# A change to a kernel

A Trainium2 kernel in raw Bass. Each change is traced through the code before it is run; then its result is given, and at the end why.

## The inputs

From the reference program:

~~~python
kernel_name = 'mk_xattn_ffn_d2_seqx_r8_d1ad93'
~~~

The reference program's inputs, by name, type and shape:

~~~text
x: float32 [4, 256, 256]
ctx_1024: float32 [4, 256, 128]
mask_BxS2_bf1: bool [4, 256]
L0_xattn_in_proj_w: float32 [256, 128]
L0_xattn_conv_w: float32 [256, 4]
L0_xattn_conv_b: float32 [256]
L0_xattn_x_proj_w: float32 [40, 256]
L0_xattn_dt_proj_w: float32 [256, 8]
L0_xattn_dt_proj_b: float32 [256]
L0_xattn_A_log: float32 [256, 16]
L0_xattn_D: float32 [256]
L0_ffn_gate_w: float32 [32, 256]
L0_ffn_w_gate_proj: float32 [32, 96, 256]
L0_ffn_w_up_proj: float32 [32, 96, 256]
L0_ffn_w_down_proj: float32 [32, 256, 96]
L1_xattn_Wq: float32 [256, 2048]
L1_xattn_Wk: float32 [128, 1024]
L1_xattn_Wv: float32 [128, 1024]
L1_xattn_Wo: float32 [2048, 256]
L1_ffn_centroids: float32 [16, 256]
L1_ffn_gate_bias: float32 [16]
L1_ffn_wg_s: float32 [256, 256]
L1_ffn_wu_s: float32 [256, 256]
L1_ffn_wd_s: float32 [256, 256]
L1_ffn_wg: float32 [16, 256, 128]
L1_ffn_wu: float32 [16, 256, 128]
L1_ffn_wd: float32 [16, 128, 256]
~~~

## The kernel

This version passes the check below. Parts that the changes do not touch are left out, as marked.

~~~python
from contextlib import ExitStack
import concourse.bass as bass
from concourse import mybir
F32 = mybir.dt.float32
F32R = mybir.dt.float32r
U8 = mybir.dt.uint8
ALU = mybir.AluOpType
ACT = mybir.ActivationFunctionType
AX_X = mybir.AxisListType.X
P = 128
BATCHES, SEQ, WIDTH = 4, 256, 256
TOKENS = BATCHES * SEQ
CHUNKS = TOKENS // P
HALVES = 2
HT = TOKENS // HALVES
HC = CHUNKS // HALVES
# ... lines 17 to 22 left out
E1, I1, TOP1 = 16, 128, 2
# ... lines 24 to 28 left out
HEADS, KV_HEADS, HD = 16, 8, 128
GROUP = HEADS // KV_HEADS
SCALE = float(HD) ** -0.5
# ... lines 32 to 35 left out
PIECE = 3 * WIDTH
WO_PIECE = GROUP * WIDTH
# ... lines 38 to 44 left out
EARLY_ROUTES = 2
LOG_CAP = 60.0
FOLD_RAW = 5
I32 = mybir.dt.int32
# ... lines 49 to 55 stand in the diff
    def __call__(self, name):
        if name not in self.made:
            self.made[name] = self.stack.enter_context(self.nc.semaphore(name))
# ... lines 59 to 61 left out
        self.engine, self.sem, self.passed = engine, sem, {}
    def wait_ge(self, name, count):
        if count > self.passed.get(name, 0):
            self.engine.wait_ge(self.sem(name), count)
            self.passed[name] = count
class Chain:
    def __init__(self, waits, name):
        self.waits, self.name, self.count = waits, name, 0
    def step(self, instruction):
        self.count += 1
        instruction.then_inc(self.waits.sem(self.name), 1)
    def settle(self):
        self.waits.wait_ge(self.name, self.count)
def product3(e, out, w_hi, w_lo, m_hi, m_lo, first, last):
    e.matmul(out, w_hi, m_hi, start=first, stop=False)
    e.matmul(out, w_hi, m_lo, start=False, stop=False)
    return e.matmul(out, w_lo, m_hi, start=False, stop=last)
def build(nc, x, ctx_t, key_mask, in_proj_t, ssm_small, x_proj_t, dt_proj_t, gate_t, centroids_t, gate_bias,
          ffn0_w, attn_proj_w, attn_out_w, ffn1_w, out):
    stack = ExitStack()
    with stack:
        sem = Signals(nc, stack)
        top, region_of = [(nc.sbuf_base + 63) // 64 * 64], {}
        def place(name, shape, dtype=F32):
            size = 1
            for n in shape[1:]:
                size *= n
            size *= 1 if dtype == U8 else 4
            t = nc.alloc_sbuf_tensor_at(name, shape, dtype, offset=top[0])
            region_of[name] = top[0]
            top[0] += (size + 31) // 32 * 32
            return t
        def split_pair(name, shape):
            return (place(name + "_hi", shape, F32R), place(name + "_lo", shape, F32R))
        identity = place("identity", [P, P])
        x_tok = place("x_tok", [P, CHUNKS, WIDTH])
# ... lines 98 to 112 left out
        mean_var = [place(f"mean_var{h}", [P, HC, 2]) for h in range(HALVES)]
# ... lines 114 to 116 left out
        x_norm = place("x_norm", [P, HC, ROW])
# ... lines 118 to 174 left out
        for i, parts in enumerate((("u_sb", "delta"), ("delta_u", "z_gate"))):
            pair = []
# ... lines 177 to 209 left out
        ends = place("ends", [P, TOP1 + 1, HC])
        slot_of_token = [place(f"slot_of_token{h}", [P, TOP1, HC], I32) for h in range(HALVES)]
        blocks_of = place("blocks_of", [P, E1])
        base_of = place("base_of", [P, E1])
        numbers = place("numbers", [P, BLOCKS])
        compared = place("compared", [P, 8, E1])
        begun = place("begun", [P, BLOCKS])
        expert_of = [place(f"expert_of{h}", [P, BLOCKS], I32) for h in range(HALVES)]
# ... lines 218 to 220 left out
        slot_numbers = place("slot_numbers", [P, BLOCKS])
        assert top[0] <= region_of["small_sb"]
        top[0] = attention_end
        slots_in = [place(f"slots_in{i}", [P, 2, ROW]) for i in range(3)]
        assert top[0] <= region_of["experts"]
        top[0] = region_of["ctx_hi"]
        slots_gate = [place(f"slots_gate{i}", [P, 2, I1]) for i in range(2)]
        slots_hid = [place(f"slots_hid{i}", [P, 2, I1]) for i in range(2)]
        hid_t = [place(f"hid_t{i}", [P, 2 * P]) for i in range(2)]
# ... lines 230 to 239 stand in the diff
        banks = stack.enter_context(nc.psum_tensor("bank", [P, 8, 512], F32))
        bank = [banks[:, i, :] for i in range(8)]
        decay_bank = [banks[:, 2 + EH * i:2 + EH * (i + 1), :] for i in range(2)]
        bc_dram = nc.dram_tensor("bc_scratch", (2 * DS, TOKENS), F32).ap()
# ... lines 244 to 251 stand in the diff
            return src.partition_broadcast(p).rearrange("p a n -> p (a n)")
        conv_w = [small_sb[:, :, j] for j in range(DC)]
        conv_b, skip_d, dt_bias = (small_sb[:, :, DC + j] for j in range(3))
        a_log = small_sb[:, :, DC + 3:]
        groups = [(h, kv) for h in range(HALVES) for kv in range(KV_HEADS)]
        heads = [(h, kv, q, b) for h, kv in groups for q in range(GROUP) for b in range(HB)]
        GROUPS, HEAD_UNITS = len(groups), len(heads)
        units0 = [(c, h) for h in range(HALVES) for c in range(FFN0_CHUNKS)]
        units1 = [(c, h) for h in range(HALVES) for c in range(SHARED_CHUNKS)]
        U0, U1 = len(units0), len(units1)
        units = [(0, c, h) for c, h in units0] + [(1, c, h) for c, h in units1]
        routed = [layer == 0 for layer, c, _ in units]
        muls = [sum(routed[:u + 1]) for u in range(len(units))]
        pieces, piece_freed, piece_of, out_piece = [], [], {}, {}
        for u in range(U0):
            piece_of[u] = len(pieces)
            pieces.append(ffn0_w[units0[u][0]])
            piece_freed.append(("down", u + 1))
# ... lines 270 to 282 left out
        for u in range(U0, U0 + U1):
            _, c, h = units[u]
            piece_of[u] = FFN1_PIECES + c
            if h == 0:
                pieces.append(ffn1_w[c])
                piece_freed.append(("down", u + SHARED_CHUNKS + 1))
        PIECES = len(pieces)
        def slot_of(p):
            n = p - WHOLE
            return (n + SPLIT) % (SPLIT + MORE_SPLIT) if n < WIDE_PIECES else (n - WIDE_PIECES) % SPLIT
        split_slot = [slot_of(p) for p in range(PIECES)]
# ... lines 294 to 302 left out
        split_in0.update({u: u + 2 for u in range(FFN0_CHUNKS, U0)})
        split_in_attention = {1: U0 + 2, 2: U0 + 3, 3: U0 + 4, 4: U0 + 5}
# ... lines 305 to 312 stand in the diff
        def half_and_pair(r):
            return divmod(r, PAIRS)
        def blocks_in(r):
            return min(2, BLOCKS - 2 * (r % PAIRS))
        def rows_of(dram, r):
            h, pair = half_and_pair(r)
# ... lines 319 to 327 stand in the diff
            return min(u for u, (n, _, h) in enumerate(units) if (n, h) == (layer, half))
        def ffn0_segments(c):
# ... lines 330 to 338 left out
        for u in range(len(units)):
            if routed[u]:
# ... lines 341 to 343 left out
        routed_units = [u for u in range(len(units)) if routed[u]]
# ... lines 345 to 348 left out
        def finished(k):
            if k in (4, 5):
                return "down", last_of(0, half_of(k)) + 1
            if k in (6, 7):
                return "out", HEADS * (half_of(k) + 1)
            return "down", last_of(1, half_of(k)) + 1
# ... lines 355 to 358 left out
        def added(k, pair):
            return "added", 2 * (k - 4) + pair + 1
        def acc_ready(k, pair):
            if k == 4:
                return "acc_ready", pair + 1
# ... lines 364 to 370 stand in the diff
        SCALAR_NORMS = (3, 4, 5, 6)
        bank_of = {}
# ... lines 373 to 386 left out
        def _(e):
# ... lines 388 to 446 left out
            def turn_acc(k, pair, ring=(0, 1)):
                at.wait_ge("acc_copy", 2)
                ps = misc(("acc", k, pair), added(k, pair), ring)
                for j in range(2):
                    tok = slice((2 * pair + j) * P, (2 * pair + j + 1) * P)
                    for w in range(WH):
                        last = e.transpose(ps[:, j * WIDTH + w * P:j * WIDTH + (w + 1) * P], acc_sb[:, w, tok],
                                           identity[:, :])
                last.then_inc(sem("acc_ready"), 1)
            def add_products(k, rows_hi, rows_lo, hi, lo, first, final):
                for pair in range(HC // 2):
                    b = acc_banks(k)[pair]
                    ps = take(b, added(k, pair)) if first else bank[b]
                    for j in range(2):
                        tok = slice((2 * pair + j) * P, (2 * pair + j + 1) * P)
                        last = product3(e, ps[:, j * WIDTH:(j + 1) * WIDTH], rows_hi[:, tok], rows_lo[:, tok],
                                        hi, lo, first and j == 0, final and j == 1)
                    if final and pair == 0:
                        last.then_inc(sem("acc_ready"), 1)
                return last
            def turn_x(k, w, ring=(0, 1)):
# ... lines 468 to 474 stand in the diff
                at.wait_ge("ld_late", 64)
                ps = misc(("logits", 0), ("route_t", 1), (2, 3))
# ... lines 477 to 517 left out
            def down_whole(u):
                first = u == first_of(0, 0)
# ... lines 520 to 526 left out
                last.then_inc(sem("down"), 1)
# ... lines 528 to 545 left out
            def down(u):
                layer, c, half = units[u]
                if whole(u):
                    down_whole(u)
                    return
                first, final = u == first_of(layer, half), u == last_of(layer, half)
                hi, lo = w_split[split_slot[piece_of[u]]]
                s_hi, s_lo = hidden_split[u % 3]
                at.wait_ge("hid_lo", nth_pair(u))
                k = sums_of(layer, half)
                if k == 4:
                    for w in range(WH):
                        cut = slice(2 * WIDTH + w * P, 2 * WIDTH + (w + 1) * P)
                        last = product3(e, bank[acc_banks(k)[w]][:, :], hi[:, cut], lo[:, cut], s_hi[:, :], s_lo[:, :],
                                        False, final)
                else:
                    last = add_products(k, s_hi, s_lo, hi[:, 2 * WIDTH:], lo[:, 2 * WIDTH:], first, final)
                last.then_inc(sem("down"), 1)
# ... lines 564 to 709 left out
            def head_output(i):
                half, kv, q, b = heads[i]
                g, j = i // (GROUP * HB), i // HB
                at.wait_ge("ctx_tok_lo", HALVES)
# ... lines 714 to 721 left out
            def project_out(i):
# ... lines 723 to 730 left out
                first, final = (kv, q) == (0, 0), (kv, q) == (KV_HEADS - 1, GROUP - 1)
                cut = slice(q * WIDTH, (q + 1) * WIDTH)
                add_products(6 + half, h_hi, h_lo, hi[:, cut], lo[:, cut], first, final).then_inc(sem("out"), 1)
            expert = {}
            def find_experts(r):
                if r >= ROUNDS:
                    return
                h, pair = half_and_pair(r)
                at.wait_ge("expert_of", h + 1)
                for j in range(blocks_in(r)):
                    expert[r, j] = e.value_load(expert_of[h][0:1, 2 * pair + j:2 * pair + j + 1],
                                                min_val=0, max_val=E1 - 1)
            def turn_slots(r):
                if r >= ROUNDS:
                    return
                n = blocks_in(r)
                at.wait_ge(f"ld_slots{r % 3}", 16 * (r // 3 + 1))
                ps = take(0, ("slots_t", r + 1))
# ... lines 749 to 755 stand in the diff
                at.wait_ge("slots_t", r + 1)
                ps = take(4 + r % 2, ("slots_hid", r + 1))
                for j in range(blocks_in(r)):
                    for w in range(WH):
                        last = e.matmul(ps[:, j * WIDTH:(j + 1) * WIDTH].rearrange("p (k i) -> p k i", k=2),
                                        slots_t[r % 2][:, w, j * P:(j + 1) * P],
                                        experts[:, bass.ds(expert[r, j] * 3, 2), w * P:(w + 1) * P],
                                        start=w == 0, stop=w == WH - 1)
                last.then_inc(sem("slots_gate_up"), 1)
            def turn_hid(r):
                if not 0 <= r < ROUNDS:
# ... lines 767 to 769 left out
                for j in range(blocks_in(r)):
                    last = e.transpose(ps[:, j * P:(j + 1) * P], slots_hid[r % 2][:, j, :], identity[:, :])
                last.then_inc(sem("hid_turn"), 1)
            def down_slots(r):
                if not 0 <= r < ROUNDS:
# ... lines 775 to 815 left out
            for r in range(1, ROUNDS + 2):
# ... lines 817 to 819 left out
                if 1 < r < ROUNDS:
# ... lines 821 to 829 left out
                    transition(7, 8, routing)
                if r == 5:
                    transition(7, 11, routing)
# ... lines 833 to 843 stand in the diff
        @block.scalar
        def _(e):
            at = Waits(e, sem)
            def copy(out, source, name):
                e.activation(out, source, ACT.Copy).then_inc(sem(name), 1)
            def first_tap(h, c):
                at.wait_ge("proj_in", 2 * h + c + 1)
                e.activation(u_sb[:, h, c, :], bank[2 + 2 * h + c][:, :], ACT.Copy,
# ... lines 852 to 856 left out
            def move_x_dbl(h):
                at.wait_ge("x_dbl", h + 1)
                copy(x_dbl[:, h * HT:(h + 1) * HT], bank[6][0:DR + 2 * DS, :], "x_dbl_sb")
# ... lines 860 to 893 left out
            def make_skip(h):
                at.wait_ge("conv", 2 * HALVES)
# ... lines 896 to 901 left out
            def round_weights(p):
# ... lines 903 to 909 left out
                elif split_before[p] is None:
                    at.wait_ge("down", 1 + max(w for w in range(WHOLE) if w % WHOLE_SLOTS // 2 == split_slot[p]))
# ... lines 912 to 947 left out
            def normalise_x(k, chunks=range(HC)):
                h = half_of(k)
# ... lines 950 to 956 stand in the diff
            def transition(k, step):
                if step == 0:
# ... lines 959 to 970 left out
            def activate_gate(u):
                at.wait_ge("gate", u + 1)
# ... lines 973 to 976 left out
            def round_hidden(u):
# ... lines 978 to 980 left out
                at.wait_ge("down", u - 2)
# ... lines 982 to 1115 left out
            for i in range(HEAD_UNITS + 4):
# ... lines 1117 to 1134 left out
                if HEAD_UNITS // 2 + 10 <= i <= HEAD_UNITS // 2 + 12:
                    transition(6, i - HEAD_UNITS // 2 - 5)
                if i == HEAD_UNITS // 2 + 14:
                    raise_logits(6)
                if i == HEAD_UNITS:
                    copy_slots(0)
                if i == HEAD_UNITS + 1:
                    activate_slots(0)
                    copy_slots(1)
                if i == HEAD_UNITS + 2:
                    copy_slots(2)
                    activate_slots(1)
            for r in range(1, ROUNDS + 2):
# ... lines 1148 to 1152 left out
                if r == 3:
                    transition(7, 5)
                    transition(7, 6)
# ... lines 1156 to 1164 stand in the diff
                        activate_gate(u)
                    if "up" in sides:
                        round_hidden(u)
            activate_gate(U0 + 2)
            round_hidden(U0 + 2)
            activate_gate(U0 + 3)
            round_hidden(U0 + 3)
        @block.vector
        def _(e):
# ... lines 1174 to 1179 left out
            def convolve(h, c):
# ... lines 1181 to 1184 left out
                for back in range(1, DC):
                    late = out[:, :, back:]
                    last = e.scalar_tensor_tensor(out=late, in0=x_in[:, :, :SEQ - back],
                                                  scalar=conv_w[DC - 1 - back][:, c:c + 1], in1=late,
                                                  op0=ALU.mult, op1=ALU.add)
                    if back < DC - 1:
                        own.step(last)
                        own.settle()
                last.then_inc(sem("conv"), 1)
            def chunk_stats(h, j):
                own.step(e.bn_stats(stats[h][:, j, :], x_tok[:, h * HC + j, :]))
            def find_variance(h):
                own.settle()
                for j in range(HC):
                    own.step(e.bn_aggr(mean_var[h][:, j, :], stats[h][:, j, :]))
                own.settle()
                e.tensor_scalar(rstd[h][:, :], mean_var[h][:, :, 1], LN_EPS, None, ALU.add).then_inc(sem("var"), 1)
            def normalise_x(k):
                at.wait_ge("x_turn", 2 * (k - 2))
                own.settle()
                h = half_of(k)
                at.wait_ge("rstd", k + 1)
# ... lines 1207 to 1213 stand in the diff
                h = half_of(k)
                at.wait_ge("rstd", k + 1)
                at.wait_ge("x_norm", k - 2)
                e.scalar_tensor_tensor(out=x_shift[:, :], in0=mean_var[h][:, :, 0], scalar=-1.0, in1=rstd[h][:, :],
                                       op0=ALU.mult, op1=ALU.mult).then_inc(sem("shift"), 1)
            def find_z_shift(h):
                at.wait_ge("rstd", h + 1)
                e.scalar_tensor_tensor(out=z_shift[:, h * HC:(h + 1) * HC], in0=mean_var[h][:, :, 0], scalar=-1.0,
                                       in1=rstd[h][:, :], op0=ALU.mult, op1=ALU.mult).then_inc(sem("shift"), 1)
            def make_delta_u(h):
# ... lines 1224 to 1228 left out
                for c in range(EH):
                    at.wait_ge("delta", 2 * h + c + 1)
                    at.wait_ge("u", 2 * h + c + 1)
                    e.tensor_tensor(delta_u[:, h, c, :], delta[:, h, c, :], u_sb[:, h, c, :],
                                    ALU.mult).then_inc(sem("delta_u"), 1)
            def scan_drive(h, n):
# ... lines 1235 to 1237 left out
                at.wait_ge("conv", 2 * HALVES)
# ... lines 1239 to 1241 left out
                e.tensor_tensor(drive[i % 2][:, :, :], delta_u[:, h, :, :],
                                b_rows[i % 3][:, :].unsqueeze(1).broadcast_to([P, EH, HT]),
                                ALU.mult).then_inc(sem("drive"), 1)
            def scan_state(h, n):
# ... lines 1246 to 1250 left out
                e.tensor_tensor_scan(flat2(state[i % 2][:, :, :]), flat2(factor[:, :, :]),
                                     flat2(drive[i % 2][:, :, :]), 0.0, ALU.mult, ALU.add).then_inc(sem("state"), 1)
            def scan_read(h, n):
# ... lines 1254 to 1259 left out
                e.tensor_tensor(read_out[n % 4][:, :, :], state[i % 2][:, :, :],
                                c_rows[i % 3][:, :].unsqueeze(1).broadcast_to([P, EH, HT]),
                                ALU.mult).then_inc(sem("read"), 1)
            def gate_y(h):
                at.wait_ge("y_sum", (h + 1) * (DS + 1))
                for b in range(HB):
                    at.wait_ge("z_gate", h * HB + b + 1)
                    t = h * HC + 2 * b
                    e.tensor_tensor(bank[b][:, :], bank[b][:, :], z_gate[:, t:t + 2, :].rearrange("p t w -> p (t w)"),
                                    ALU.mult).then_inc(sem("y_gated"), 1)
            def add_to_x(t, b, name, count):
                two = x_tok[:, t:t + 2, :].rearrange("p t w -> p (t w)")
                e.tensor_tensor(two, two, bank[b][:, :], ALU.add).then_inc(sem(name), 1)
# ... lines 1273 to 1303 left out
            def weigh_eight(k):
# ... lines 1305 to 1313 left out
                e.tensor_tensor(route_w[:, :, :], route_w[:, :, :],
                                route_sum[:, :].unsqueeze(2).broadcast_to([P, HC, E0]),
                                ALU.mult).then_inc(sem("route_w"), 1)
            def bound_logits(k):
# ... lines 1318 to 1322 left out
                e.scalar_tensor_tensor(out=route_a[:, 1, :, 0:E1], in0=route_a[:, 0, :, 0:E1], scalar=2.0, in1=turned,
                                       op0=ALU.mult, op1=ALU.subtract).then_inc(sem("shifted"), 1)
            def divide_affinity(k):
# ... lines 1326 to 1332 left out
                e.tensor_tensor(logits[:, :, 0:E1], route_a[:, 0, :, 0:E1], rest,
                                ALU.mult).then_inc(sem("affinity"), 1)
# ... lines 1335 to 1369 left out
            def weigh_two(k):
# ... lines 1371 to 1373 left out
                e.tensor_tensor(route_w[:, :, 0:E1], route_w[:, :, 0:E1],
                                route_sum[:, :].unsqueeze(2).broadcast_to([P, HC, E1]),
                                ALU.mult).then_inc(sem("route_w"), 1)
            def count_blocks(k):
# ... lines 1378 to 1382 left out
                for more in range(2, HT // P):
                    own.settle()
                    own.step(e.scalar_tensor_tensor(out=blocks_of[:, :], in0=counts, scalar=float(more * P),
                                                    in1=blocks_of[:, :], op0=ALU.is_gt, op1=ALU.add))
                own.settle()
                own.step(e.tensor_tensor_scan(base_of[:, :], every[:, 0:E1], blocks_of[:, :], 0.0, ALU.mult, ALU.add))
            def find_places(k):
                r = router_of(k)
                ps = bank[bank_of["places", r]]
                own.settle()
                own.step(e.tensor_tensor(base_of[:, :], base_of[:, :], blocks_of[:, :], ALU.subtract))
                own.settle()
                e.scalar_tensor_tensor(out=place_of[:, :, :], in0=base_of[:, :].unsqueeze(1).broadcast_to([P, HC, E1]),
                                       scalar=float(P), in1=ps[:, 0:HC * E1].rearrange("p (j n) -> p j n", j=HC),
                                       op0=ALU.mult, op1=ALU.add).then_inc(sem("base"), 1)
                at.wait_ge("base", r - 1)
                own.step(e.scalar_tensor_tensor(out=place_of[:, :, :], in0=place_of[:, :, :], scalar=1.0,
                                                in1=sel[:, :, :], op0=ALU.add, op1=ALU.mult))
            def find_slots(k):
                r, h = router_of(k), half_of(k)
                own.settle()
                own.step(e.tensor_reduce(ends[:, 0, :], place_of[:, :, :], AX_X, ALU.max))
                own.step(e.tensor_reduce(ends[:, 2, :], place_of[:, :, :], AX_X, ALU.add))
                own.settle()
                own.step(e.tensor_tensor(ends[:, 1, :], ends[:, 2, :], ends[:, 0, :], ALU.subtract))
                own.settle()
                e.tensor_scalar(slot_of_token[h][:, :, :], ends[:, 0:TOP1, :], -1.0, None,
                                ALU.add).then_inc(sem("slot_of"), 1)
            def find_expert_of(k, parts=range(0, BLOCKS, 8)):
                r, h = router_of(k), half_of(k)
                own.settle()
                for b in parts:
                    n = min(8, BLOCKS - b)
                    own.step(e.tensor_tensor(compared[:, 0:n, :],
                                             numbers[:, b:b + n].unsqueeze(2).broadcast_to([P, n, E1]),
                                             base_of[:, :].unsqueeze(1).broadcast_to([P, n, E1]), ALU.is_gt))
                    own.settle()
                    own.step(e.tensor_reduce(begun[:, b:b + n], compared[:, 0:n, :], AX_X, ALU.add))
                    own.settle()
                if parts[-1] + 8 < BLOCKS:
                    return
                e.tensor_scalar(expert_of[h][:, :], begun[:, :], -1.0, None, ALU.add).then_inc(sem("expert_of"), 1)
            def find_weights(k, choices=range(TOP1)):
                h = half_of(k)
                own.settle()
                at.wait_ge("route_w", router_of(k) + 1)
                for m in choices:
                    own.step(e.tensor_tensor(chosen[:, :, :], place_of[:, :, :],
                                             ends[:, m, :].unsqueeze(2).broadcast_to([P, HC, E1]), ALU.is_equal))
                    own.settle()
                    own.step(e.tensor_tensor(chosen[:, :, :], chosen[:, :, :], route_w[:, :, 0:E1], ALU.mult))
# ... lines 1434 to 1444 left out
            def add_acc(k, pair):
                at.wait_ge(*acc_ready(k, pair))
                if k == 8:
                    at.wait_ge("routed", TOP1 * HC)
                if k == 9:
                    at.wait_ge("routed", TOP1 * HC + 2 * pair + 2)
                add_to_x(half_of(k) * HC + 2 * pair, bank_of["acc", k, pair] if k == 4 else acc_banks(k)[pair],
                         *added(k, pair))
                if k == 4:
                    pair_stats(k, pair)
# ... lines 1455 to 1483 left out
            def multiply_hidden(u):
                at.wait_ge("silu", u + 1)
                at.wait_ge("up", u + 1)
                g, h = gated[u % 2][:, :], bank[gate_up_banks(u)[1]][:, :]
                if whole(u):
                    e.tensor_tensor(h, g, h, ALU.mult).then_inc(sem("mul"), 1)
                    at.wait_ge("mul", muls[u])
                    if u < EARLY_ROUTES:
                        at.wait_ge("early_route", u + 1)
                    else:
                        at.wait_ge(f"ld_route{route_slot[u]}", route_landed[u])
                    at.wait_ge("down", u - 2)
                    e.tensor_tensor(hidden_whole[u % 3][:, :], h, route_bc[route_slot[u]][:, :],
                                    ALU.mult).then_inc(sem("hid"), 1)
                elif routed[u]:
                    e.tensor_tensor(h, g, h, ALU.mult).then_inc(sem("mul"), 1)
                    at.wait_ge("mul", muls[u])
                    at.wait_ge(f"ld_route{route_slot[u]}", route_landed[u])
                    e.tensor_tensor(h, h, route_bc[route_slot[u]][:, :], ALU.mult).then_inc(sem("hid"), 1)
                else:
                    e.scalar_tensor_tensor(out=h, in0=g, scalar=SHARED_RATIO, in1=h, op0=ALU.mult,
                                           op1=ALU.mult).then_inc(sem("hid"), 1)
            def rest_hidden(u):
                if whole(u):
                    return
                hi, lo = hidden_split[u % 3]
                at.wait_ge("hid_hi", nth_pair(u))
                split_rest(lo[:, :], bank[gate_up_banks(u)[1]][:, :], hi[:, :], "hid_lo")
# ... lines 1512 to 1519 left out
            at.wait_ge("conv", 2 * HALVES)
# ... lines 1521 to 1527 left out
            e.tensor_scalar(decay[:, :, :], decay[:, :, :], -1.0, None, ALU.mult).then_inc(sem("decay_ready"), 1)
# ... lines 1529 to 1557 left out
            for u in range(U0):
# ... lines 1559 to 1565 left out
                if u == U0 - 8:
                    at.wait_ge("ld_late", 64)
                    e.tensor_scalar(mask_bias[:, :, :], mask_u8[:, :, :], 1.0, -MASKED, ALU.subtract,
                                    ALU.mult).then_inc(sem("mask_bias"), 1)
# ... lines 1570 to 1622 left out
            def multiply_slots(r):
                if r >= ROUNDS:
                    return
                n = blocks_in(r)
                at.wait_ge("slots_silu", r + 1)
                at.wait_ge("hid_turn", r - 1)
                e.tensor_tensor(slots_hid[r % 2][:, 0:n, :], slots_gate[r % 2][:, 0:n, :],
                                bank[4 + r % 2][:, :].rearrange("p (j k i) -> p j k i", j=2, k=2)[:, 0:n, 1, :],
                                ALU.mult).then_inc(sem("slots_hid"), 1)
            def copy_hid(r):
                if not 0 <= r < ROUNDS:
                    return
                n = blocks_in(r) * P
# ... lines 1636 to 1638 left out
            def keep_slots(r):
                if not 0 <= r < ROUNDS:
                    return
# ... lines 1642 to 1659 stand in the diff
                        at.wait_ge("routed", h * HC * TOP1 + j + 1)
                    e.scalar_tensor_tensor(out=x_tok[:, h * HC + j, :], in0=back[:, m * HC + j, :],
                                           scalar=weight_of[h][:, m, j:j + 1], in1=x_tok[:, h * HC + j, :],
                                           op0=ALU.mult, op1=ALU.add).then_inc(sem("routed"), 1)
            def route_first_half(i):
                if i == 4:
                    add_acc(6, 0)
                    add_acc(6, 1)
# ... lines 1668 to 1702 left out
            for i in range(2, HEAD_UNITS + 4):
# ... lines 1704 to 1707 left out
                route_first_half(i - HEAD_UNITS // 2)
                if i < HEAD_UNITS:
                    invert_sum(i)
                if 0 <= i - 3 < HEAD_UNITS:
# ... lines 1712 to 1714 left out
                if i < HEAD_UNITS and i % HB == 0:
                    rest_projected(i // (GROUP * HB) + 1, i // HB % GROUP)
                if i == 3:
                    add_acc(5, 0)
                    add_acc(5, 1)
# ... lines 1720 to 1723 left out
                if i == 11:
                    find_x_shift(5)
                if i in (13, 15):
# ... lines 1727 to 1732 stand in the diff
                if r == 5:
                    transition(7, 9)
                    transition(7, 10)
# ... lines 1736 to 1739 left out
                find_rows(r + 1)
# ... lines 1741 to 1751 left out
                    transition(7, 13)
                if r == 10:
                    find_weights(7)
# ... lines 1755 to 1772 stand in the diff
            own = Chain(at, "gpsimd_chain")
            def scale_norm(h, count):
                at.wait_ge("consts", 3)
# ... lines 1776 to 1785 left out
            e.memset(identity[:, :], 0.0).then_inc(sem("consts"), 1)
            at.wait_ge("consts", 1)
            e.affine_select(out=identity[:, :], in_=identity[:, :], compare_op=ALU.not_equal, fill=1.0, base=0,
                            pattern=[[-1, P]], channel_multiplier=1).then_inc(sem("consts"), 1)
# ... lines 1790 to 1793 left out
            e.affine_select(out=route_pick[:, :], in_=route_pick[:, :], compare_op=ALU.is_ge, fill=0.0, base=0,
                            pattern=[[1, EARLY_ROUTES * P]], channel_multiplier=-I0).then_inc(sem("consts"), 1)
            at.wait_ge("consts", 6)
            e.affine_select(out=route_pick[:, :], in_=route_pick[:, :], compare_op=ALU.is_ge, fill=0.0, base=I0 - 1,
                            pattern=[[-1, EARLY_ROUTES * P]], channel_multiplier=I0).then_inc(sem("consts"), 1)
# ... lines 1799 to 1806 left out
            def scan_drive(h, n):
# ... lines 1808 to 1813 left out
                e.tensor_tensor(drive[i % 2][:, :, :], delta_u[:, h, :, :],
                                b_rows[i % 3][:, :].unsqueeze(1).broadcast_to([P, EH, HT]),
                                ALU.mult).then_inc(sem("drive"), 1)
# ... lines 1817 to 1826 left out
            def make_sort_consts():
                at.wait_ge("up", WHOLE)
# ... lines 1829 to 1831 left out
                at.wait_ge("consts", 15)
                e.affine_select(out=earlier[:, :], in_=earlier[:, :], compare_op=ALU.is_ge, fill=0.0, base=-1,
# ... lines 1834 to 1841 stand in the diff
                m, j = divmod(i, HC)
# ... lines 1843 to 1864 stand in the diff
                    make_sort_consts()
                if u in split_in0:
                    rest_weights(split_in0[u])
                if u == FFN0_CHUNKS + 4:
                    scale_norm(0, 5)
                if u == U0 - 8:
# ... lines 1871 to 1875 left out
            def normalise(i):
# ... lines 1877 to 1880 left out
                own.step(e.tensor_tensor(row_scale[i % 3][:, :], row_scale[i % 3][:, :],
                                         any_valid[:, t:t + 1].broadcast_to([P, 2]), ALU.mult))
                own.settle()
                e.tensor_tensor(probs[i % 3][:, :, :], probs[i % 3][:, :, :],
                                row_scale[i % 3][:, :].unsqueeze(2).broadcast_to([P, 2, SEQ]),
                                ALU.mult).then_inc(sem("normed"), 1)
            for i in range(HEAD_UNITS + 4):
                if i < HEAD_UNITS:
# ... lines 1889 to 1893 left out
                if i == HEAD_UNITS // 2 + 7:
                    scale_norm(0, 7)
                if 0 <= i - HEAD_UNITS // 2 - 21 < TOP1 * HC:
# ... lines 1897 to 1911 stand in the diff
            at = Waits(e, sem)
            def load(dst, src, name):
                e.dma_start(dst, src).then_inc(sem(name), 16)
            def fetch(p):
                if p >= PIECES:
                    return
                if p < WHOLE:
                    at.wait_ge("down", p - WHOLE_SLOTS + 1)
# ... lines 1920 to 1922 left out
                    load(w_whole[p % WHOLE_SLOTS][:, :], pieces[p], f"ld_whole{p % WHOLE_SLOTS}")
                    return
                at.wait_ge("w_lo", nth_split(p) - RAW)
                if U0 <= p < FFN1_PIECES:
# ... lines 1927 to 1929 left out
                load(w_raw[r][:, 0:pieces[p].shape[-1]], pieces[p], f"ld_raw{r}")
# ... lines 1931 to 1974 left out
            def store_out(k, pair):
                t = half_of(k) * HC + 2 * pair
                at.wait_ge("added", 2 * (k - 4) + pair + 1)
                at.wait_ge("routed", (k - 8) * TOP1 * HC + HC + 2 * pair + 2)
                e.dma_start(out_dram[:, t:t + 2, :], x_tok[:, t:t + 2, :]).then_inc(sem("out_stored"), 16)
# ... lines 1980 to 2030 left out
            for u in range(U0):
# ... lines 2032 to 2041 left out
            def clear_slots(h):
                at.wait_ge("consts", 13)
                e.dma_start(slots_dram[h].rearrange("(b p) w -> p b w", p=P),
                            nothing[:, :].unsqueeze(1).broadcast_to([P, BLOCKS, ROW])).then_inc(sem("cleared"), 16)
            def load_expert(x):
                at.wait_ge("y_added", 2 * HALVES)
                load(experts[:, 3 * x:3 * x + 3, :].rearrange("p k n -> p (k n)"), ffn1_w[SHARED_CHUNKS + x], "ld_experts")
            def load_slots(r):
                if r >= ROUNDS:
# ... lines 2051 to 2065 stand in the diff
                if i == 2:
                    clear_slots(0)
                if i == 6:
                    clear_slots(1)
                if i in EXPERT_LOADS:
                    load_expert(EXPERT_LOADS[i])
            for r in range(3):
# ... lines 2073 to 2087 stand in the diff
            at.wait_ge("bc_stored", 16 * HALVES)
            for i in range(2):
                at.wait_ge(f"fold_stored{i}", 16 * KV_HEADS // 2)
            at.wait_ge("route_stored", 16 * HALVES)
            at.wait_ge("out_stored", 16 * CHUNKS // 2)
def kernel(**inputs):
# ... lines 2094 to 2099 left out
    def ffn_chunks(gate, up, down):
        n = gate.shape[1] // P
        sides = [wide(w).reshape(P, WH, n, P).transpose(2, 0, 1, 3).reshape(n, P, WIDTH) for w in (gate, up)]
        return np.concatenate([*sides, down.reshape(n, P, WIDTH)], axis=2)
# ... lines 2104 to 2106 left out
    ffn1_routed = ffn_chunks(a["L1_ffn_wg"].transpose(1, 0, 2).reshape(WIDTH, E1 * I1),
# ... lines 2108 to 2141 left out
~~~

## The check

Each version is built for the chip and then run in the instruction-level simulator with its race detector on. The run must end, and the outputs must be finite and agree with the reference within bounds. A version can fail by a data race, a semaphore race, a deadlock, NaN or inf, wrong values, a read of memory that it has not written, or a refusal by the build. The simulator fills memory that was never written with NaN and refuses most reads of bytes that still belong to an earlier tile.

## Change 1, to the kernel above

~~~diff
--- before.py
+++ after.py
@@ -49,7 +49,8 @@
 BLOCKS = HT * TOP1 // P + E1 - 1
 PAIRS = (BLOCKS + 1) // 2
 ROUNDS = HALVES * PAIRS
-ROW = WIDTH + 1
+ROW = WIDTH + 2
+OUTS = 6
 class Signals:
     def __init__(self, nc, stack):
         self.nc, self.stack, self.made = nc, stack, {}
@@ -230,10 +231,10 @@
         assert top[0] <= region_of["mask_bias"]
         top[0] = region_of["mask_bias"]
         slots_t = [place(f"slots_t{i}", [P, WH, 2 * P]) for i in range(2)]
-        slots_out = [place(f"slots_out{i}", [P, 2, WIDTH]) for i in range(3)]
+        slots_out = [place(f"slots_out{i}", [P, 2, WIDTH]) for i in range(OUTS)]
         back = place("back", [P, TOP1 * HC, WIDTH])
-        x_again = place("x_again", [P, HC, ROW])
-        row_of_slot = place("row_of_slot", [P, PAIRS, 2], I32)
+        row_of_slot = place("row_of_slot", [P, ROUNDS, 2], I32)
+        row_found = place("row_found", [P, 2])
         assert top[0] <= attention_end
         top[0] = max(attention_end, experts_end)
         assert max(scan_end, top[0]) <= nc.sbuf_usable_end, (scan_end, top[0], nc.sbuf_usable_end)
@@ -244,8 +245,7 @@
         fold_dram = nc.dram_tensor("fold_scratch", (KV_HEADS, P, 2 * WO_PIECE), F32).ap()
         route_dram = [nc.dram_tensor(f"route_scratch{h}", (E0, HT), F32).ap() for h in range(HALVES)]
         slots_dram = [nc.dram_tensor(f"slots_scratch{h}", (BLOCKS * P, ROW), F32).ap() for h in range(HALVES)]
-        outs_dram = [nc.dram_tensor("outs_scratch", (BLOCKS * P, WIDTH), F32).ap()]
-        back_dram = nc.dram_tensor("back_scratch", (BLOCKS * P + TOP1 * HT, WIDTH), F32).ap()
+        back_dram = [nc.dram_tensor(f"back_scratch{h}", (BLOCKS * P + TOP1 * HT, WIDTH), F32).ap() for h in range(HALVES)]
         x_dram = x.rearrange("b (c p) w -> p (b c) w", p=P)
         out_dram = out.rearrange("b (c p) w -> p (b c) w", p=P)
         def rows(src, p):
@@ -305,8 +305,7 @@
         split_in_attention.update({4 * m + 3 + k: U0 + 4 + 2 * m + k for m in range(1, GROUPS) for k in range(2)})
         split_in_attention = {i: p for i, p in split_in_attention.items() if p < FFN1_PIECES}
         assert sorted([0, 1, 2, 3, *split_in0.values(), *split_in_attention.values()]) == list(range(FFN1_PIECES))
-        FILLED = {PAIRS - 6: (U0, ("gate",)), PAIRS - 5: (U0, ("up",)), PAIRS - 3: (U0 + 1, ("gate",)),
-                  PAIRS - 2: (U0 + 1, ("up",))}
+        FILLED = {PAIRS - 6: (U0, ("gate",)), PAIRS - 5: (U0, ("up",)), ROUNDS + 1: (U0 + 1, ("gate", "up"))}
         EXPERT_LOADS = {8 + 2 * x: x for x in range(E1)}
         def out_bank(r):
             return 3 if r % 2 == 1 and 9 <= r <= ROUNDS - 2 else 2
@@ -319,9 +318,7 @@
             n = blocks_in(r)
             return dram[h][2 * pair * P:(2 * pair + n) * P, :].rearrange("(j p) w -> p j w", p=P)
         def outs_left(r):
-            if r < PAIRS + 3:
-                return f"outs_stored{r % 3}", 16 * (r // 3)
-            return f"outs_sent{r % 3}", 16 * sum(blocks_in(n) for n in range(PAIRS + r % 3, r, 3))
+            return f"outs_sent{r % OUTS}", 16 * sum(blocks_in(n) for n in range(r % OUTS, r, OUTS))
         def last_of(layer, half):
             return max(u for u, (n, _, h) in enumerate(units) if (n, h) == (layer, half))
         def first_of(layer, half):
@@ -364,7 +361,7 @@
             return ("acc_ready", k - 2) if pair == 0 else finished(k)
         def gate_up_banks(u):
             if u >= U0:
-                return ((3, 3), (3, 3), (3, 7), (4, 5))[u - U0]
+                return ((3, 3), (4, 5), (3, 7), (4, 5))[u - U0]
             return 4 + 2 * (u % 2), 5 + 2 * (u % 2)
         def router_of(k):
             return {2: 0, 3: 1, 6: 2, 7: 3}[k]
@@ -468,7 +465,7 @@
                 at.wait_ge("x_norm", k - 1)
                 ps = misc(("xt", k, w), ("xt_lo", 2 * (k - 2) + w + 1), ring)
                 for j in range(HC):
-                    last = e.transpose(ps[:, j * P:(j + 1) * P], x_norm[:, j, w * P:(w + 1) * P], identity[:, :])
+                    last = e.transpose(ps[:, j * P:(j + 1) * P], x_norm[:, j, 1 + w * P:1 + (w + 1) * P], identity[:, :])
                 last.then_inc(sem("x_turn"), 1)
             def route_logits_whole():
                 at.wait_ge("xt_whole", WH)
@@ -749,7 +746,7 @@
                 for j in range(n):
                     for w in range(WH):
                         last = e.transpose(ps[:, (w * 2 + j) * P:(w * 2 + j + 1) * P],
-                                           slots_in[r % 3][:, j, w * P:(w + 1) * P], identity[:, :])
+                                           slots_in[r % 3][:, j, 1 + w * P:1 + (w + 1) * P], identity[:, :])
                 last.then_inc(sem("slots_turn"), 1)
             def gate_up_slots(r):
                 at.wait_ge("ld_experts", 16 * E1)
@@ -833,11 +830,10 @@
                 if r in FILLED:
                     u, sides = FILLED[r]
                     gate_up(u, sides)
-                if r == PAIRS - 3:
+                if r == PAIRS - 2:
                     down(U0)
-                if r == PAIRS:
-                    down(U0 + 1)
             gate_up(U0 + 2)
+            down(U0 + 1)
             gate_up(U0 + 3)
             down(U0 + 2)
             down(U0 + 3)
@@ -950,7 +946,7 @@
                 at.wait_ge("shift", HALVES + SCALAR_NORMS.index(k) + 1)
                 at.wait_ge("x_turn", 2 * (k - 2))
                 for j in chunks:
-                    last = e.activation(x_norm[:, j, 0:WIDTH], x_tok[:, h * HC + j, :], ACT.Identity,
+                    last = e.activation(x_norm[:, j, 1:1 + WIDTH], x_tok[:, h * HC + j, :], ACT.Identity,
                                         bias=x_shift[:, j:j + 1], scale=rstd[h][:, j:j + 1])
                 if chunks[-1] == HC - 1:
                     last.then_inc(sem("x_norm"), 1)
@@ -1156,9 +1152,6 @@
                 if r == 4:
                     transition(7, 7)
                     transition(7, 8)
-                if r == 5:
-                    at.wait_ge("x_norm", 6)
-                    e.activation(x_again[:, :, 0:WIDTH], x_norm[:, :, 0:WIDTH], ACT.Copy).then_inc(sem("token_rows"), 1)
                 if r in FILLED:
                     u, sides = FILLED[r]
                     if "gate" in sides:
@@ -1207,7 +1200,7 @@
                 if k == 7:
                     at.wait_ge("scattered0", 16 * TOP1 * HC)
                 for j in range(HC):
-                    last = e.tensor_scalar(x_norm[:, j, 0:WIDTH], x_tok[:, h * HC + j, :], mean_var[h][:, j, 0:1],
+                    last = e.tensor_scalar(x_norm[:, j, 1:1 + WIDTH], x_tok[:, h * HC + j, :], mean_var[h][:, j, 0:1],
                                            rstd[h][:, j:j + 1], ALU.subtract, ALU.mult)
                 last.then_inc(sem("x_norm"), 1)
             def find_x_shift(k):
@@ -1642,18 +1635,23 @@
                 n = blocks_in(r)
                 at.wait_ge("slots_down", r + 1)
                 at.wait_ge(*outs_left(r))
-                e.tensor_copy(slots_out[r % 3][:, 0:n, :].rearrange("p j w -> p (j w)"),
+                e.tensor_copy(slots_out[r % OUTS][:, 0:n, :].rearrange("p j w -> p (j w)"),
                               bank[out_bank(r)][:, 0:n * WIDTH]).then_inc(sem("slots_out"), 1)
             def find_rows(r):
-                if PAIRS <= r < ROUNDS:
+                if r < ROUNDS:
+                    first, n = 2 * (r % PAIRS), blocks_in(r)
                     at.wait_ge(f"ld_slots{r % 3}", 16 * (r // 3 + 1))
-                    first, n = 2 * (r - PAIRS), blocks_in(r)
-                    e.tensor_tensor(row_of_slot[:, r - PAIRS, 0:n], slots_in[r % 3][:, 0:n, WIDTH],
-                                    slot_numbers[:, first:first + n], ALU.max).then_inc(sem("row_of_slot"), 1)
+                    own.settle()
+                    own.step(e.tensor_tensor(row_found[:, 0:n], slots_in[r % 3][:, 0:n, 0],
+                                             slots_in[r % 3][:, 0:n, ROW - 1], ALU.max))
+                    own.settle()
+                    at.wait_ge("token_rows", 3)
+                    e.tensor_tensor(row_of_slot[:, r, 0:n], row_found[:, 0:n], slot_numbers[:, first:first + n],
+                                    ALU.max).then_inc(sem("row_of_slot"), 1)
             def add_routed(h, parts=range(TOP1 * HC)):
                 for i in parts:
                     m, j = 1 - i // HC, i % HC
-                    at.wait_ge(*((f"back{m}", 16) if h else ("gathered", 16 * TOP1 * HC)))
+                    at.wait_ge(f"back{m}", 16 * (h + 1))
                     if m == 0 and h == 1:
                         at.wait_ge(*added(9, j // 2))
                     if m == 0:
@@ -1727,6 +1725,9 @@
                     rest_x(5, (i - 13) // 2)
                 if i == HEAD_UNITS + 2:
                     multiply_slots(0)
+                if i == HEAD_UNITS + 3:
+                    find_rows(0)
+                    find_rows(1)
             add_acc(7, 0)
             add_acc(7, 1)
             for r in range(1, ROUNDS + 2):
@@ -1755,18 +1756,18 @@
                 if r in FILLED and "up" in FILLED[r][1]:
                     multiply_hidden(FILLED[r][0])
                     rest_hidden(FILLED[r][0])
-                if r in (PAIRS + 10, PAIRS + 11):
-                    add_routed(0, range(HC * (r - PAIRS - 10), HC * (r - PAIRS - 9)))
+                if PAIRS + 8 <= r <= PAIRS + 11:
+                    add_routed(0, range(2 * (r - PAIRS - 8), 2 * (r - PAIRS - 7)))
+            multiply_hidden(U0 + 2)
+            rest_hidden(U0 + 2)
             add_acc(8, 0)
             add_acc(8, 1)
-            multiply_hidden(U0 + 2)
-            rest_hidden(U0 + 2)
             multiply_hidden(U0 + 3)
             rest_hidden(U0 + 3)
             add_routed(1, range(HC))
-            for pair in range(HC // 2):
-                add_acc(9, pair)
-                add_routed(1, range(HC + 2 * pair, HC + 2 * pair + 2))
+            add_acc(9, 0)
+            add_acc(9, 1)
+            add_routed(1, range(HC, TOP1 * HC))
         @block.gpsimd
         def _(e):
             at = Waits(e, sem)
@@ -1834,8 +1835,9 @@
                                 pattern=[[1, P]], channel_multiplier=-1).then_inc(sem("consts"), 1)
                 e.iota(slot_numbers[:, :], pattern=[[P, BLOCKS]], base=0, channel_multiplier=1,
                        allow_small_or_imprecise_dtypes=True).then_inc(sem("token_rows"), 1)
-                e.iota(x_norm[:, :, WIDTH], pattern=[[P, HC]], base=BLOCKS * P, channel_multiplier=1,
-                       allow_small_or_imprecise_dtypes=True).then_inc(sem("token_rows"), 1)
+                for m, side in enumerate((ROW - 1, 0)):
+                    e.iota(x_norm[:, :, side], pattern=[[P, HC]], base=BLOCKS * P + m * HT, channel_multiplier=1,
+                           allow_small_or_imprecise_dtypes=True).then_inc(sem("token_rows"), 1)
                 e.iota(numbers[:, :], pattern=[[1, BLOCKS]], base=1, channel_multiplier=0,
                        allow_small_or_imprecise_dtypes=True).then_inc(sem("consts"), 1)
             def scatter_x(h, i):
@@ -1843,22 +1845,17 @@
                 at.wait_ge("x_norm", 5 + h)
                 at.wait_ge("slot_of", h + 1)
                 at.wait_ge("cleared", 16 * HALVES)
-                at.wait_ge("token_rows", 4 if h == 1 and m == 1 else 2)
-                e.indirect_dma_start(slots_dram[h], bass.IndirectOffsetOnAxis(slot_of_token[h][:, m, j:j + 1], 0),
-                                     (x_again if h == 1 and m == 1 else x_norm)[:, j, :], None).then_inc(sem(f"scattered{h}"), 16)
-            def gather_out(m, j):
-                for r in range(PAIRS - 3, PAIRS):
-                    at.wait_ge(*outs_left(r + 3))
-                e.indirect_dma_start(
-                    back[:, m * HC + j, :], None, outs_dram[0][0:(BLOCKS - m) * P, :],
-                    bass.IndirectOffsetOnAxis(slot_of_token[0][:, m, j:j + 1], 0)
-                ).then_inc(sem("gathered"), 16)
+                at.wait_ge("token_rows", 3)
+                side = slice(0, ROW - 1) if m else slice(1, ROW)
+                e.indirect_dma_start(slots_dram[h][:, 0:ROW - 1],
+                                     bass.IndirectOffsetOnAxis(slot_of_token[h][:, m, j:j + 1], 0),
+                                     x_norm[:, j, side], None, element_offset=1 - m).then_inc(sem(f"scattered{h}"), 16)
             def scatter_outs(r):
                 at.wait_ge("slots_out", r + 1)
-                at.wait_ge("row_of_slot", r - PAIRS + 1)
+                at.wait_ge("row_of_slot", r + 1)
                 for j in range(blocks_in(r)):
-                    e.indirect_dma_start(back_dram, bass.IndirectOffsetOnAxis(row_of_slot[:, r - PAIRS, j:j + 1], 0),
-                                         slots_out[r % 3][:, j, :], None).then_inc(sem(f"outs_sent{r % 3}"), 16)
+                    e.indirect_dma_start(back_dram[r // PAIRS], bass.IndirectOffsetOnAxis(row_of_slot[:, r, j:j + 1], 0),
+                                         slots_out[r % OUTS][:, j, :], None).then_inc(sem(f"outs_sent{r % OUTS}"), 16)
             for u in range(U0):
                 n = u + AHEAD
                 if u == FFN0_CHUNKS:
@@ -1897,15 +1894,13 @@
                     scatter_x(0, i - HEAD_UNITS // 2 - 21)
             scale_norm(1, 8)
             at.wait_ge("x_norm", 6)
-            e.iota(x_again[:, :, WIDTH], pattern=[[P, HC]], base=BLOCKS * P + HT, channel_multiplier=1,
-                   allow_small_or_imprecise_dtypes=True).then_inc(sem("token_rows"), 1)
             rest_weights(FFN1_PIECES)
             rest_weights(FFN1_PIECES + 1)
+            for r in range(5):
+                scatter_outs(r)
             for i in range(TOP1 * HC):
                 scatter_x(1, i)
-            for r in range(PAIRS, ROUNDS):
-                if r - PAIRS < TOP1 * HC:
-                    gather_out(1 - (r - PAIRS) // HC, (r - PAIRS) % HC)
+            for r in range(5, ROUNDS):
                 scatter_outs(r)
         @block.sync
         def _(e):
@@ -2051,15 +2046,16 @@
                     return
                 at.wait_ge(f"scattered{r // PAIRS}", 16 * TOP1 * HC)
                 at.wait_ge("slots_turn", r - 2)
-                if r - 3 >= PAIRS:
-                    at.wait_ge("row_of_slot", r - 3 - PAIRS + 1)
+                at.wait_ge("row_of_slot", r - 2)
                 load(slots_in[r % 3][:, 0:blocks_in(r), :], rows_of(slots_dram, r), f"ld_slots{r % 3}")
-            def store_slots(r):
-                if not 0 <= r < PAIRS:
-                    return
-                at.wait_ge("slots_out", r + 1)
-                e.dma_start(rows_of(outs_dram, r),
-                            slots_out[r % 3][:, 0:blocks_in(r), :]).then_inc(sem(f"outs_stored{r % 3}"), 16)
+            def load_back(h, m):
+                at.wait_ge("routed", h * TOP1 * HC)
+                last = (h + 1) * PAIRS - m
+                for r in range(last - OUTS, last):
+                    at.wait_ge(*outs_left(r + OUTS))
+                first = BLOCKS * P + m * HT
+                load(back[:, m * HC:(m + 1) * HC, :],
+                     back_dram[h][first:first + HT, :].rearrange("(j p) w -> p j w", p=P), f"back{m}")
             for i in range(HEAD_UNITS):
                 if i in split_in_attention:
                     fetch(split_in_attention[i] + 2)
@@ -2073,15 +2069,11 @@
                 load_slots(r)
             for r in range(ROUNDS + 2):
                 load_slots(r + 3)
-                store_slots(r - 2)
-            def load_back(m):
-                at.wait_ge("routed", TOP1 * HC)
-                for r in range(ROUNDS - m - 3, ROUNDS - m):
-                    at.wait_ge(*outs_left(r + 3))
-                load(back[:, m * HC:(m + 1) * HC, :],
-                     back_dram[BLOCKS * P + m * HT:BLOCKS * P + (m + 1) * HT, :].rearrange("(j p) w -> p j w", p=P), f"back{m}")
-            load_back(1)
-            load_back(0)
+                if r == PAIRS + 5:
+                    load_back(0, 1)
+                    load_back(0, 0)
+            load_back(1, 1)
+            load_back(1, 0)
             for k in (8, 9):
                 for pair in range(HC // 2):
                     store_out(k, pair)
~~~

### Trace

1. Diff in order.
   - `ROW` 257→258, `OUTS` = 6.
   - `slots_out` 3→6 buffers; `x_again` removed; `row_of_slot` has 24 rounds; `row_found` is new.
   - `outs_dram` goes; there are two `back_dram`.
   - `FILLED`, `outs_left` and `gate_up_banks` change (U0+1 moves to banks 4,5).
   - `x_norm` and `slots_in` payload shifts to columns 1..256.
   - `down(U0)` moves to r=10 and `down(U0+1)` to the tail.
   - The ACT copy into `x_again` is removed.
   - `find_rows` runs for every round; `add_routed` waits on `back{m}`.
   - Vector tail is reordered.
   - Two side iotas, `scatter_x` with `element_offset`, `gather_out` and `store_slots` removed, `load_back(h, m)` added.

2. Constants. BLOCKS = 512·2/128+15 = 23, PAIRS = 12, ROUNDS = 24. `blocks_in` is 2, except 1 at r=11 and r=23.

3. Row tags. The iotas write column 257 with 2944+128j+p (m=0) and column 0 with 3456+128j+p (m=1). For m=1, source columns 0..256 go to row columns 0..256. For m=0, source columns 1..257 go to offset 1, so columns 1..257. The unwritten side keeps the cleared zero. `row_found` is the max of columns 0 and 257, hence the tag, and the second max with `slot_numbers` (0..2943) keeps the tag or gives an empty slot its own number. `load_back` reads from 2944+512m. Consistent.

4. Does the destination `slots_dram[h][:, 0:ROW - 1]` step 258 or 257 elements per index? The tensor's row is 258, and the slice alone keeps that pitch. The Trainium skill does not say how the builder forms the factor, so no fault is shown.

5. `token_rows`: `slot_numbers` is 1 and the iotas are 2 and 3, all from gpsimd. Both waits are for 3. The removed iota and the removed ACT copy made up the old third and fourth, and no changed line waits for 4. Normalising writes columns 1..256 only, so k=7 leaves the tags intact. Its wait `scattered0` 128 protects the half-0 source. `scatter_x(1, …)` waits `x_norm` 6. The removed copy took `x_again` and its last reader along.

6. `find_rows(0)`: waits `ld_slots0` 16, writes `row_found`, settles, then writes `row_of_slot[:, 0]`. Then `find_rows(1)` at once overwrites `row_found` while the previous max may be reading it: is that a hazard? It is write-after-read on VectorE, whose queue the Trainium skill's TensorE page calls strict FIFO. Its VectorE warning concerns a read after a write, and here the `own.settle()` between the two maxes covers exactly that. The later read precedes nothing stale. No fault shown.

7. `slots_in` reuse. `load_slots(3)` waits `slots_turn` 1 and `row_of_slot` 1, and the second max follows the first by a settled wait, so both column reads are done. Middle: r=12 waits 10 and 10. Last: r=23 waits 21. `find_rows(r+1)` runs ahead of need at r=1 (2) up to r=22 (23). No cycle.

8. `slots_out`. `keep_slots(6)` waits `outs_sent0` 32, `keep_slots(17)` waits `outs_sent5` 32+16 = 48, and `keep_slots(23)` waits 48+32 = 80. Each buffer's next scatters need the new `slots_out`, which needs the full old count, so increments from different rounds cannot fill each other's wait.

9. gpsimd order. `scatter_outs(0..4)`, then `scatter_x(1)`, then 5..23. `keep_slots` through 10 needs only scatters 0..4. `keep_slots(11)` needs scatter 5, behind `scatter_x(1)`, which needs `slot_of` 2. Half-1 routing must be finished before round 12 anyway, and the visible steps (9 and 10 at r=5, weights at r=10) come before. The exact line for `find_slots` is left out, but the printed positions give no cycle.

10. `load_back(0, 1)` at sync r=17: last=11, rounds 5..10, waits `outs_sent5` 32 and the others for n and n+6. This covers rounds 0..10. May the lesser slot lie in block 22? A larger slot belongs to a later expert, whose block would be 23, so no. `load_back(0, 0)` adds round 11 by `outs_sent5` 48. Neither needs `load_slots(21)`. For h=1, m=1 covers through 22 and m=0 through 23.

11. `back` reuse. h=1 waits `routed` 8, after all h=0 additions in rounds 20..23. `back1` and `back0` go 16 then 32, with the second load issued after the first was consumed. `add_acc(9, 1)` waits `routed` 12, satisfied by `add_routed(1, range(HC))`. The m=0 parts then wait `added` and `routed` 9+j. `store_out` counts stay met.

12. Tail. Round 25 is in `range(1, 26)`. PE does U0+1 in banks 4,5, then U0+2 in 3,7, then `down(U0+1)`, then U0+3 in 4,5. ACT and vector follow the same unit order. `round_hidden(U0+3)` waits `down` U0+1, given by `down(U0)`. U0+3 takes 4,5 after U0+1's hidden, which vector finishes in round 25.

13. Does bank 7 belong to `acc_banks(8)`? If so `gate_up(U0+2)` would wait for `added` that depends on the later `down(U0+1)`, a cycle. `acc_banks` is left out. The vector order, `multiply_hidden(U0 + 2)` before `add_acc(8, 0)`, agrees with the PE order only if the banks are separate. Unresolved, no printed conflict.

14. `row_of_slot` is now written at i = HEAD_UNITS+3, before `add_acc(7, 0)`. It sits 4096+12288+8192 = 24576 bytes above `mask_bias`, over attention storage. Is that storage dead? `find_rows(0)` waits for `ld_slots0`, which does not itself follow the last head. The buffer at that offset is left out, so an overlap with a live one cannot be shown.

15. Space: `slots_out` +6144, `x_again` −4128, `row_of_slot` and `row_found` +128, so about +2.1 KB inside a region bounded by an assert whose total cannot be formed. `x_norm` and `slots_in` keep their rounded sizes (4128, 2080).

16. Weighing: row tags, counts and reuse all close. The residual risks are the early `row_of_slot` write over attention storage (race) and bank 7 (deadlock), neither shown by a printed line. The riskiest new access with a closing line is the refill of `slots_in`, closed by `at.wait_ge("row_of_slot", r - 2)`. The forecast is a pass.

Verdict before the run: it passes the check (chance of passing: 68 in 100).

### Result

The version was refused by the build.

~~~text
AssertionError: indirect_dma_start: the indexed AP [[258, 2944], [1, 257]] (in_ when in_offset is given, out when out_offset is given) must be contiguous. The chip reads each indexed row at base + index * (product of the sizes after the offset axis) and ignores the AP's strides. Index a contiguous view instead, for example flatten the tensor and multiply the indices by the real row stride.
  line 2131, in kernel: build(nc, *args)
  line 1771, in build: @block.gpsimd
  line 1894, in _: scatter_x(0, i - HEAD_UNITS // 2 - 21)
  line 1850, in scatter_x: e.indirect_dma_start(slots_dram[h][:, 0:ROW - 1],
~~~

## Trying a fix

The message refuses `slots_dram[h][:, 0:ROW - 1]` in `scatter_x`. With `ROW = WIDTH + 2` = 258, the slice has pitch 258 but 257 columns over 2944 rows. The indexed address steps by the product of the sizes after the axis, 257, so slot s would start s elements too early. The change's narrowed destination set this off, and step 4 wrongly trusted the pitch. This repair takes a whole 258-column row as destination, yet both choices must still be told apart from one `x_norm`. Both can send the same row: column 257 holds the token's first tag, and column 0 the token's larger slot. A slot below that number is the second choice and adds `HT`. Cleared rows hold zeros and keep their own number. This needs neither scaled indices nor an element offset. The other printed indirect destination, `back_dram`, is indexed whole.

~~~diff
--- before.py
+++ after.py
@@ -1399,4 +1399,5 @@
                 own.settle()
                 own.step(e.tensor_tensor(ends[:, 1, :], ends[:, 2, :], ends[:, 0, :], ALU.subtract))
+                own.step(e.tensor_scalar(x_norm[:, :, 0], ends[:, 0, :], -1.0, None, ALU.add))
                 own.settle()
                 e.tensor_scalar(slot_of_token[h][:, :, :], ends[:, 0:TOP1, :], -1.0, None,
@@ -1643,8 +1644,12 @@
                     at.wait_ge(f"ld_slots{r % 3}", 16 * (r // 3 + 1))
                     own.settle()
+                    at.wait_ge("token_rows", 2)
+                    at.wait_ge("row_of_slot", r)
                     own.step(e.tensor_tensor(row_found[:, 0:n], slots_in[r % 3][:, 0:n, 0],
-                                             slots_in[r % 3][:, 0:n, ROW - 1], ALU.max))
+                                             slot_numbers[:, first:first + n], ALU.is_gt))
                     own.settle()
-                    at.wait_ge("token_rows", 3)
+                    own.step(e.scalar_tensor_tensor(out=row_found[:, 0:n], in0=row_found[:, 0:n], scalar=float(HT),
+                                                    in1=slots_in[r % 3][:, 0:n, ROW - 1], op0=ALU.mult, op1=ALU.add))
+                    own.settle()
                     e.tensor_tensor(row_of_slot[:, r, 0:n], row_found[:, 0:n], slot_numbers[:, first:first + n],
                                     ALU.max).then_inc(sem("row_of_slot"), 1)
@@ -1836,7 +1841,6 @@
                 e.iota(slot_numbers[:, :], pattern=[[P, BLOCKS]], base=0, channel_multiplier=1,
                        allow_small_or_imprecise_dtypes=True).then_inc(sem("token_rows"), 1)
-                for m, side in enumerate((ROW - 1, 0)):
-                    e.iota(x_norm[:, :, side], pattern=[[P, HC]], base=BLOCKS * P + m * HT, channel_multiplier=1,
-                           allow_small_or_imprecise_dtypes=True).then_inc(sem("token_rows"), 1)
+                e.iota(x_norm[:, :, ROW - 1], pattern=[[P, HC]], base=BLOCKS * P, channel_multiplier=1,
+                       allow_small_or_imprecise_dtypes=True).then_inc(sem("token_rows"), 1)
                 e.iota(numbers[:, :], pattern=[[1, BLOCKS]], base=1, channel_multiplier=0,
                        allow_small_or_imprecise_dtypes=True).then_inc(sem("consts"), 1)
@@ -1846,9 +1850,7 @@
                 at.wait_ge("slot_of", h + 1)
                 at.wait_ge("cleared", 16 * HALVES)
-                at.wait_ge("token_rows", 3)
-                side = slice(0, ROW - 1) if m else slice(1, ROW)
-                e.indirect_dma_start(slots_dram[h][:, 0:ROW - 1],
-                                     bass.IndirectOffsetOnAxis(slot_of_token[h][:, m, j:j + 1], 0),
-                                     x_norm[:, j, side], None, element_offset=1 - m).then_inc(sem(f"scattered{h}"), 16)
+                at.wait_ge("token_rows", 2)
+                e.indirect_dma_start(slots_dram[h], bass.IndirectOffsetOnAxis(slot_of_token[h][:, m, j:j + 1], 0),
+                                     x_norm[:, j, :], None).then_inc(sem(f"scattered{h}"), 16)
             def scatter_outs(r):
                 at.wait_ge("slots_out", r + 1)
~~~

The destination is whole, so its step is 258. The column 0 write settles before `slot_of`, which every scatter awaits; for half 1 it follows `normalise_x(7)` and its wait for `scattered0` 128. Tags stay 2944 and 3456 upwards, and all values are exact in fp32. `token_rows` now ends at 2, as both waits expect. Left over are faults the refusal hid: the early `row_of_slot` write over attention storage, the space total and bank 7 at the tail. Chance of passing: 66 in 100.

The patched version passed the check.

The run confirms that the patch cures the fault for the check: the indexed row is whole, and the build and the run go through; the patched version was not run on a chip. The text before that run calls the early `row_of_slot` write, the space total and bank 7 faults that the refusal hid. They were open risks, and the check found no fault in any of them. The refusal did not hide the space total either: the printed space asserts stand before the block in which the build stopped, so they had already held. It gives up the two source windows and the second tag column. That column 0 is written after `normalise_x(7)` rests on left-out lines. The added `at.wait_ge("row_of_slot", r)`, unexplained in the cause, was not tested alone, so its need is unproven.

## Why change 1 failed

The rule comes from the message: an indirect DMA ignores the strides of the indexed AP and steps by the product of the sizes after the offset axis, so that AP must be contiguous. `element_offset=1 - m` adds a constant and cannot mend a pitch error that grows with the slot. Before the change, the scatter indexed the whole `slots_dram[h]`, whose product and pitch were equal.

On a chip. The build refuses this version, so no program exists and nothing reaches a chip.

The trace in hindsight. Step 4 went wrong. It asked whether the step is 258 or 257, asserted "the slice alone keeps that pitch", and then closed with "no fault is shown" on the absence of a rule. The printed code showed what was new: the indexed operands before the change were full-width tensors or a leading-row slice such as `outs_dram[0][0:(BLOCKS - m) * P, :]`, while this one names fewer columns than its pitch.

Step 6 closed too soon as well. `find_rows(1)` overwrites `row_found` while only `own` is settled, yet the last reader in `find_rows(0)` increments `row_of_slot`, not the chain. Queue order was taken to cover that write-after-read. The patched version waits for `row_of_slot` at r before the overwrite. No run shows whether the detector would have objected without that wait, so a data race there is unproven.

The counts in steps 7, 8 and 10 recount correctly. Step 16 says that row tags and reuse "all close", while the row positions in step 3 rest on the pitch assumed in step 4 and the reuse of `row_found` had no wait. It lists neither among the residual risks.

To carry over. When a change alters the view that an indirect DMA indexes, for example by narrowing it, compare the product of the sizes after the offset axis with the real row pitch; if they differ, the indexed view is not contiguous and the build refuses it.
